# A change to a kernel

A Trainium2 kernel in raw Bass. Each change is traced through the code before it is run; then its result is given, and at the end why.

## The inputs

From the reference program:

~~~python
kernel_name = 'mk_hybrid_d1_jaxref_r8_1ef91c'
~~~

The reference program's inputs, by name, type and shape:

~~~text
L0_attn_a_x: float32 [4, 1024, 128]
L0_attn_a_Wq: float32 [128, 128]
L0_attn_a_Wk: float32 [128, 128]
L0_attn_a_Wv: float32 [128, 128]
L0_attn_a_lambda_params: float32 [4]
L0_attn_a_g1: float32 [128]
L0_attn_a_g2: float32 [8]
L0_attn_a_g3: float32 [128]
L0_attn_a_W1: float32 [128, 128]
L0_attn_a_W2: float32 [128, 128]
L0_attn_b_w_qkv: float32 [384, 128]
L0_attn_b_w_out: float32 [128, 128]
L0_attn_b_b_out: float32 [128]
L0_ffn_gate_w: float32 [32, 128]
L0_ffn_gate_up_w: float32 [32, 128, 128]
L0_ffn_down_w: float32 [32, 128, 64]
~~~

## The kernel

This version passes the check below. Parts that the changes do not touch are left out, as marked.

~~~python
from contextlib import ExitStack
import numpy as np
import concourse.bass as bass
from concourse import mybir
F32 = mybir.dt.float32
F32R = mybir.dt.float32r
BF16 = mybir.dt.bfloat16
I32 = mybir.dt.int32
ALU = mybir.AluOpType
ACT = mybir.ActivationFunctionType
AX_X = mybir.AxisListType.X
P = 128
ROWS, SEQ, D = 4, 1024, 128
T = 4
GT = T * P
G = SEQ // GT
TILES = SEQ // P
H, HD = 16, 8
HALF = HD // 2
NE, ED = 32, 64
TOP = 8
CH = NE * ED // P
MOE = 2 * G
QUARTERS = 4
EACH = CH // QUARTERS
QB = 32
WIN = 64
KW = WIN + QB
HG = P // QB
NB = P // QB
# ... lines 31 to 38 left out
DEEP = 3
LAG = 3
# ... lines 41 to 46 stand in the diff
           "seq_turn", "keys", "queries", "values", "proj")
TURN_OF = {"x_stats": "x_turn", "m_stats": "moe_turn", "s_stats": "seq_turn"}
def ahead(*steps):
    return [(name, n, 1) for name, n in steps]
def own(*steps):
    return [(name, n, 0) for name, n in steps]
# ... lines 53 to 56 left out
PLAN = {
# ... lines 58 to 74 left out
    ("moe", 1): {
# ... lines 76 to 84 left out
        9: own(("s_apply", 0)) + ahead(("wred", 4)),
        10: own(("seq_turn", 0)) + ahead(("h_sum", 0), ("x_add", 0)),
        11: own(("keys", 0)) + ahead(("kvsum", 5)),
        12: own(("values", 0)) + ahead(("wterm", 5)),
# ... lines 89 to 108 stand in the diff
        1: ahead(("kvsum", 6)),
        2: ahead(("wterm", 6)),
        3: own(("m_apply", 3)) + ahead(("wred", 6)),
        4: own(("moe_turn", 3), ("z_hi", 3)) + ahead(("kvsum", 7)),
# ... lines 113 to 124 left out
    ("moe", 3): {
# ... lines 126 to 137 left out
        12: ahead(("mlp1", 1)) + next_but_one(("attend", 0)),
        13: ahead(("mlp2", 1)) + next_but_one(("qscale", 0)),
        14: next_but_one(("kvsum", 0)),
        15: ahead(("m_stats", 1), ("m_rstd", 1)),
# ... lines 142 to 171 stand in the diff
    for row in range(ROWS):
        for stage in PLAN:
            for at in slots_of(stage):
                yield from slot_steps(row, stage, at)
# ... lines 176 to 182 left out
def hybrid_block(nc, x, wqkv_a, lam, g1, g2, g3, w1, w2, wqkv_b, wout, bout, wgate, wg, wu, wd, out):
    x_rows = x.rearrange("(r t p) d -> r p t d", r=ROWS, p=P)
    out_rows = out.rearrange("(r t p) d -> r p t d", r=ROWS, p=P)
    with ExitStack() as ctx:
        def sb(name, shape, dt=F32):
            return ctx.enter_context(nc.sbuf_tensor(name, shape, dt))
        def sem(name):
            return ctx.enter_context(nc.semaphore(name))
# ... lines 191 to 195 left out
        gate_hi, gate_lo = sb("gate_hi", [P, NE * ED], F32R), sb("gate_lo", [P, NE * ED], F32R)
        up_hi, up_lo = sb("up_hi", [P, NE * ED], F32R), sb("up_lo", [P, NE * ED], F32R)
# ... lines 198 to 213 left out
        qkv = sb("qkv", [P, T, 3 * D])
        elu = sb("elu", [P, T, 2 * D])
# ... lines 216 to 223 left out
        attnT = sb("attnT", [P, GT])
        z_hi, z_lo = sb("z_hi", [P, DEEP, GT], F32R), sb("z_lo", [P, DEEP, GT], F32R)
        logits, top, neg_top = sb("logits", [P, T, NE]), sb("top", [P, T, TOP]), sb("neg_top", [P, T])
        expd, replaced = sb("expd", [P, T, NE]), sb("replaced", [P, T, NE])
        top_sum, top_inv = sb("top_sum", [P, T]), sb("top_inv", [P, T])
        comb, combT = sb("comb", [P, T, NE]), sb("combT", [NE, 2, GT])
        comb_dram = nc.dram_tensor("comb_dram", (DEEP, NE, GT), F32, kind="Internal").ap()
        spread_w = sb("spread_w", [P, 2, EACH, GT])
# ... lines 232 to 238 left out
        neg_max, prob_sum, prob_inv = (sb(n, [P, 2, NB * HG]) for n in ("neg_max", "prob_sum", "prob_inv"))
        probs = sb("probs", [P, 2, NB * HG, KW])
        probsT = sb("probsT", [KW, NB, HG * P])
        mixT = sb("mixT", [P, TILES, P])
        mix_part = sb("mix_part", [P, 3, P])
        bank = [ctx.enter_context(nc.psum_tensor(f"bank{i}", [P, 512], F32))[:] for i in range(8)]
        side = bank[SIDE_BANK]
        x_loaded, x_stored = (sem("x_loaded_0"), sem("x_loaded_1")), sem("x_stored")
        attn_a_loaded, small_loaded, down_loaded = sem("attn_a_loaded"), sem("small_loaded"), sem("down_loaded")
        gate_loaded, up_loaded = sem("gate_loaded"), sem("up_loaded")
# ... lines 249 to 255 stand in the diff
        qkv_ready, relu_ready, exp_ready, elu_ready, q_ready = (
            sem("qkv_ready"), sem("relu_ready"), sem("exp_ready"), sem("elu_ready"), sem("q_ready"))
        kv_terms_ready, kv_summed, w_terms_ready, attn_summed = (
            sem("kv_terms_ready"), sem("kv_summed"), sem("w_terms_ready"), sem("attn_summed"))
        squared, tok_summed, head_gain, head_scaled = (
            sem("squared"), sem("tok_summed"), sem("head_gain"), sem("head_scaled"))
        head_rms_ready, tok_rms_ready, gain_ready = sem("head_rms_ready"), sem("tok_rms_ready"), sem("gain_ready")
        attn_ready, attn_added, attn_a_done = sem("attn_ready"), sem("attn_added"), sem("attn_a_done")
        zhi_ready, logits_ready, top_ready, expd_ready = (
            sem("zhi_ready"), sem("logits_ready"), sem("top_ready"), sem("expd_ready"))
        comb_ready, comb_normed, combT_ready, combT_sent = (
            sem("comb_ready"), sem("comb_normed"), sem("combT_ready"), sem("combT_sent"))
        spread_loaded = sem("spread_loaded_even"), sem("spread_loaded_odd")
        gate_ready, up_ready = sem("gate_ready"), sem("up_ready")
        silu_ready, gated_ready, hid_gated = sem("silu_ready"), sem("gated_ready"), sem("hid_gated")
        down_done, y_copied, moe_done = sem("down_done"), sem("y_copied"), sem("moe_done")
        scores_ready, max_ready, probs_ready = sem("scores_ready"), sem("max_ready"), sem("probs_ready")
        inv_ready, probs_normed = sem("inv_ready"), sem("probs_normed")
        probsT_ready, probsT_copied, probsT_copied_act = (
            sem("probsT_ready"), sem("probsT_copied"), sem("probsT_copied_act"))
# ... lines 276 to 282 left out
        def wait(engine, semaphore, count):
            if count > 0:
                engine.wait_ge(semaphore, count)
# ... lines 286 to 289 left out
        def tile(row, i):
            return row * TILES + i
        def starts_stream(row, f):
            return f == G or (row == 0 and f == 0)
        def position(row, f, s):
# ... lines 295 to 303 stand in the diff
                    steps[name](of_row, n)
        def run_ahead(steps, first=0):
            for name, n, row in AHEAD[first:]:
                if name in steps:
                    steps[name](row, n)
        block = ctx.enter_context(nc.Block())
        @block.sync
        def _(sp):
            def load_rows(row, g):
                wait(sp, attn_added, group(row - 1, g) + 1)
                sp.dma_start(x_in[:, T * g:T * g + T], x_rows[row][:, T * g:T * g + T]).then_inc(x_loaded[g], 16)
            load_rows(0, 0)
            load_rows(0, 1)
            for dst, src in attn_a_loads:
                sp.dma_start(dst, src).then_inc(attn_a_loaded, 16)
            sp.dma_start(spread_w[:, 0].rearrange("p c t -> p (c t)"), wg).then_inc(gate_loaded, 16)
            sp.dma_start(spread_w[:, 1].rearrange("p c t -> p (c t)"), wu).then_inc(up_loaded, 16)
            sp.dma_start(down_w[:], wd.rearrange("(c p) d -> p c d", p=P)).then_inc(down_loaded, 16)
            for dst, src in small_loads:
                sp.dma_start(dst, src).then_inc(small_loaded, 16)
            def send_weights(fg):
                sp.wait_ge(combT_ready, fg + 1)
                for loaded in spread_loaded:
                    wait(sp, loaded, 16 * QUARTERS * (fg - 2))
                sp.dma_start(comb_dram[fg % DEEP], combT[:, fg % 2]).then_inc(combT_sent, 16)
                sp.wait_ge(combT_sent, 16 * (fg + 1))
            def spread_quarter(fg, q):
# ... lines 331 to 337 stand in the diff
                                 of_pair[e, EACH * q:EACH * (q + 1)].unsqueeze(0).broadcast_to([ED, EACH, GT]))\
                      .then_inc(spread_loaded[q % 2], 16)
            def send_values(row, g):
                sp.wait_ge(values_ready, group(row, g) + 1)
                if g == 0:
                    for loaded in vals_loaded:
                        wait(sp, loaded, 16 * row * G)
                sp.dma_start(v_dram[WIN + GT * g:WIN + GT * (g + 1)].rearrange("(t p) d -> p t d", p=P),
                             v_tok[:]).then_inc(values_sent, 16)
                sp.wait_ge(values_sent, 16 * (group(row, g) + 2))
            def load_windows(row, pair):
                wait(sp, mix_ready, tile(row, 2 * pair) - 2)
# ... lines 350 to 358 left out
            for row in range(ROWS):
                last = row == ROWS - 1
# ... lines 361 to 386 left out
        def _(pool):
# ... lines 388 to 397 left out
            pool.affine_select(out=ident[:], in_=ident[:], compare_op=ALU.not_equal, fill=1.0, base=0,
                               pattern=[[-1, P]], channel_multiplier=1).then_inc(ident_ready, 1)
# ... lines 400 to 414 stand in the diff
                const(pool.memset(head_bits[:], 1.0))
                const(pool.affine_select(out=head_bits[:], in_=head_bits[:], compare_op=ALU.is_ge, fill=0.0, base=0,
                                         pattern=[[-HG * HD, HG], [-HD, HG]], channel_multiplier=1))
                pool.affine_select(out=head_bits[:], in_=head_bits[:], compare_op=ALU.is_ge, fill=0.0,
# ... lines 419 to 430 stand in the diff
                pool.memset(keysT[:, 0:WIN], 0.0).then_inc(masks_ready, 1)
            def norm_rstd(row, kind, n):
# ... lines 433 to 443 left out
            def attend(row, i):
# ... lines 445 to 452 left out
            def h_rg(row, g):
# ... lines 454 to 458 left out
            def h_pow2(row, g):
# ... lines 460 to 462 left out
            def x_add(row, g):
                pool.wait_ge(attn_ready, group(row, g) + 1)
                wait(pool, moe_done, (row - 1) * MOE + g + 1)
                pool.tensor_tensor(x_mid[:, T * g:T * g + T], x_in[:, T * g:T * g + T], attn_sum[:],
                                   ALU.add).then_inc(attn_added, 1)
            steps = {"w_lo": w_lo, "masks": masks, "attend": attend, "h_rg": h_rg, "h_pow2": h_pow2, "x_add": x_add,
# ... lines 469 to 471 left out
            def hidden(row, f, s):
                n = chunk(row, f, s)
                if s % EACH == 0:
                    k = n // EACH
                    pool.wait_ge(spread_loaded[k % 2], 32 * (k // 2 + 1))
# ... lines 477 to 486 stand in the diff
                    kind, f = stage
                    if kind == "moe":
                        for s in range(CH):
                            hidden(row, f, s)
# ... lines 491 to 500 stand in the diff
                act.wait_ge(lam_step, 1)
                act.activation(lam_exp[:], lam_prod[:], ACT.Exp).then_inc(lam_step, 1)
            def side_product(row, name, n):
                act.wait_ge(side_ready, SIDE_AT[row, name, n] + 1)
            def copy_side(dst, row, name, n):
                side_product(row, name, n)
                act.activation(dst, side, ACT.Copy).then_inc(side_taken, 1)
# ... lines 508 to 517 left out
            def x_turn(row, g):
# ... lines 519 to 525 left out
            def expo(row, g):
                act.wait_ge(side_taken, SIDE_AT[row, "qkv", T * g + T - 1] + 1)
                act.activation(elu[:], elu[:], ACT.Exp, scale=-1.0).then_inc(exp_ready, 1)
            def qscale(row, g):
# ... lines 530 to 534 left out
            def h_sq1(row, g):
                act.wait_ge(attn_summed, tile(row, T * g + T))
                act.activation(squares[:], attn[:, g], ACT.Square).then_inc(squared, 1)
            def h_sq2(row, g):
                act.wait_ge(head_scaled, group(row, g) + 1)
                act.activation(squares[:], attn[:, g], ACT.Square).then_inc(squared, 1)
            def h_gain(row, g):
# ... lines 542 to 548 left out
            def mlp1(row, g):
# ... lines 550 to 554 left out
            def r_copy(row, f):
# ... lines 556 to 560 left out
            def weigh(row, f):
# ... lines 562 to 565 left out
            def cnorm(row, f):
# ... lines 567 to 570 left out
            def weighT(row, f):
# ... lines 572 to 577 left out
            def seq_turn(row, g):
                copy_side(seqT[:, WIN + GT * g:WIN + GT * (g + 1)], row, "seq_turn", g)
            def keys(row, g):
                copy_side(keysT[:, WIN + GT * g:WIN + GT * (g + 1)], row, "keys", g)
            def queries(row, g):
# ... lines 583 to 589 left out
            def values(row, g):
                side_product(row, "values", g)
                wait(act, values_sent, 16 * (group(row, g) + 1) if group(row, g) else 0)
                act.activation(v_tok[:].rearrange("p t d -> p (t d)"), side, ACT.Copy).then_inc(values_ready, 1)
                act.wait_ge(values_ready, group(row, g) + 1)
                act.sem_inc(side_taken, 1)
            def silu(row, f, s):
                n = chunk(row, f, s)
                act.wait_ge(gate_ready, n + 1)
                wait(act, down_done, n - WORK + 1)
                pos = position(row, f, s)
                act.activation(work[:, n % WORK], bank[GATE_BANKS[pos % DEEP]], ACT.Silu).then_inc(silu_ready, 1)
            steps = {"x_apply": lambda row, n: norm_apply(row, "x", n), "m_apply": lambda row, n: norm_apply(row, "m", n),
                     "s_apply": lambda row, n: norm_apply(row, "s", n), "x_turn": x_turn, "qkv": qkv_step, "expo": expo,
# ... lines 604 to 610 stand in the diff
                act.activation(yT[:], bank[Y_BANK], ACT.Copy).then_inc(y_copied, 1)
# ... lines 612 to 627 stand in the diff
                    if kind == "moe":
                        for s in range(CH):
# ... lines 630 to 634 left out
                    else:
                        exponentials(row, 0, 0)
                        exponentials(row, 0, 1)
# ... lines 638 to 654 stand in the diff
            steps_done = [0]
            def step(ins):
# ... lines 657 to 659 left out
            def norm_stats(row, kind, n):
                k = NORM_AT[row, kind, n]
                src = {"x": x_in, "m": x_mid if n < G else xs, "s": xs}[kind]
                if kind == "x":
                    dve.wait_ge(x_loaded[n], 16 * (row + 1))
                elif kind == "s":
                    dve.wait_ge(moe_done, row * MOE + n + 1)
                elif n < G:
                    dve.wait_ge(attn_a_done, group(row, n) + 1)
                else:
                    dve.wait_ge(attn_b_done, group(row, n - G) + 1)
                wait(dve, stats_ready, k)
                wait(dve, z_ready, k - NORM_RING + 1)
                for t in range(T):
                    ins = dve.bn_stats(stats[:, t], src[:, T * (n % G) + t])
                step(ins)
                for t in range(T):
                    ins = dve.bn_aggr(moments[:, k % NORM_RING, t], stats[:, t])
                ins.then_inc(stats_ready, 1)
            def lam_step_coef(row, n):
# ... lines 680 to 682 left out
            def elu_step(row, g):
# ... lines 684 to 686 left out
            def kvsum(row, i):
                dve.wait_ge(kv_terms_ready, tile(row, i) + 1)
                wait(dve, w_terms_ready, tile(row, i))
                dve.tensor_reduce(kv[:].rearrange("p (d e) -> p e d", e=HD),
# ... lines 691 to 700 stand in the diff
                wait(dve, attn_summed, tile(row, i))
                q = elu[:, i % T, 0:D].rearrange("p (h e) -> p h e", e=HD)
                kv_by_d = kv[:].rearrange("p (d e) -> p d e", e=HD)
                dve.tensor_tensor(w_terms[:].rearrange("p (h d e) -> p h d e", h=H, d=HD),
                                  q.unsqueeze(2).broadcast_to([P, H, HD, HD]),
                                  kv_by_d.unsqueeze(1).broadcast_to([P, H, HD, HD]), ALU.mult).then_inc(w_terms_ready, 1)
            def wred(row, i):
# ... lines 708 to 710 left out
            def h_red1(row, g):
# ... lines 712 to 720 left out
            def h_newton1(row, g):
# ... lines 722 to 727 left out
            def h_newton2(row, g):
                step(newton_round())
                newton_round().then_inc(head_rms_ready, 1)
            def h_scale(row, g):
                dve.wait_ge(head_gain, group(row, g) + 1)
                dve.tensor_tensor(attn[:, g], attn[:, g], gain[:], ALU.mult).then_inc(head_scaled, 1)
            def h_red2(row, g):
                dve.wait_ge(squared, 2 * group(row, g) + 2)
                dve.tensor_reduce(tok_ms[:], squares[:], AX_X, ALU.add).then_inc(tok_summed, 1)
            def h_sum(row, g):
# ... lines 738 to 747 left out
            def mlp2(row, g):
                dve.wait_ge(attn_added, group(row, g) + 1)
                add_side(x_mid, x_mid, g, row, "mlp2", g, attn_a_done, group(row, g) + 1)
            def z_lo_step(row, f):
# ... lines 752 to 754 left out
            def top_step(row, f):
# ... lines 756 to 764 left out
            def comb_step(row, f):
# ... lines 766 to 772 left out
                dve.reciprocal(top_inv[:], top_sum[:]).then_inc(comb_ready, 1)
            def y_back(row, f):
                if f < G:
                    wait(dve, x_stored, 16 * row)
# ... lines 777 to 779 left out
            def proj(row, g):
                add_side(xs, xs, g, row, "proj", g, attn_b_done, group(row, g) + 1)
            def gated(row, f, s):
                n = chunk(row, f, s)
                dve.wait_ge(silu_ready, n + 1)
                dve.wait_ge(up_ready, n + 1)
# ... lines 786 to 794 stand in the diff
            dve.tensor_tensor(lam_prod[:], lam_row[:, 0:4:2], lam_row[:, 1:4:2], ALU.mult).then_inc(lam_step, 1)
# ... lines 796 to 802 stand in the diff
            dve.wait_ge(head_mask_ready, 1)
            dve.tensor_scalar(q_mask[:], head_mask[:], Q_SCALE, None, ALU.mult).then_inc(head_mask_ready, 1)
            def maxima(row, i, pair):
                for hg in pair:
                    dve.wait_ge(scores_ready, tile(row, i) * HG + hg + 1)
                    wait(dve, probs_ready, (tile(row, i) - 2) * HG + hg + 1)
# ... lines 809 to 823 stand in the diff
                dve.wait_ge(mix_ready, tile(row, i) + 1)
                mix = bank[6].rearrange("p (b j q) -> p j b q", b=NB, j=HG)
                part = lambda a: a.rearrange("p (b q) -> p b q", q=QB)
                step(dve.tensor_scalar(part(mix_part[:, 0]), mix[:, 0], head_mask[:, 0:1], None, ALU.mult))
                for j in range(1, HG):
                    dst = part(mix_part[:, j]) if j < HG - 1 else part(mixT[:, i])
                    ins = dve.scalar_tensor_tensor(out=dst, in0=mix[:, j], scalar=head_mask[:, j:j + 1],
                                                   in1=part(mix_part[:, j - 1]), op0=ALU.mult, op1=ALU.add)
                    if j < HG - 1:
                        step(ins)
                    else:
                        ins.then_inc(mix_picked, 1)
            for row in range(ROWS):
                for stage in PLAN:
                    kind, f = stage
                    if kind == "moe":
                        for s in range(CH):
                            if row or f or s >= FIRST:
                                gated(row, f, s)
                            run_steps(steps, row, stage, s)
                    else:
# ... lines 845 to 863 stand in the diff
        def _(pe):
            def side_free(row, name, n):
                wait(pe, side_taken, SIDE_AT[row, name, n])
# ... lines 867 to 883 left out
            def mlp1(row, g):
                side_free(row, "mlp1", g)
                pe.matmul(side, w1_w[:], attnT[:], start=True, stop=True).then_inc(side_ready, 1)
            def mlp2(row, g):
# ... lines 888 to 892 left out
            def route(row, f):
# ... lines 894 to 901 left out
            def weighT(row, f):
# ... lines 903 to 907 left out
            def y_back(row, f):
# ... lines 909 to 913 left out
            def keys(row, g):
# ... lines 915 to 919 left out
            def queries(row, g):
# ... lines 921 to 923 left out
            def values(row, g):
# ... lines 925 to 930 left out
            def proj(row, g):
# ... lines 932 to 940 left out
            def gate_up(row, f, s):
                n, pos = chunk(row, f, s), position(row, f, s)
                cols = slice(P * s, P * (s + 1))
# ... lines 944 to 950 stand in the diff
                        pe.wait_ge(freed, n - DEEP + 1)
                    elif f == G and banks[pos] < HG:
                        pe.wait_ge(probs_ready, tile(row, TILES) * HG)
                    elif f == G:
                        for b in (NB - 2, NB - 1):
                            pe.wait_ge(*copied_of(row, TILES - 1, b))
# ... lines 957 to 959 left out
                    pe.matmul(dst, w_lo[:, cols], h, start=False, stop=True).then_inc(ready, 1)
            steps = {"x_turn": lambda row, n: turn(row, "x", n, "x_turn"),
# ... lines 962 to 981 left out
            def score(row, i, pair):
# ... lines 983 to 988 left out
                for hg in pair:
                    if i:
                        pe.wait_ge(probs_ready, (tile(row, i) - 1) * HG + hg + 1)
# ... lines 992 to 994 left out
                for b in range(NB):
                    first = P * i + QB * b
                    for hg in pair:
                        feats = slice(QB * hg, QB * (hg + 1))
                        mm = pe.matmul(bank[hg][:, KW * b:KW * (b + 1)],
                                       qm[feats, i // T, NB * (i % T) + b].rearrange("p j q -> p (j q)"),
                                       keysT[feats, first:first + KW], start=False, stop=(b == NB - 1),
                                       tile_position=(QB * hg, 0), skip_group_check=True)
# ... lines 1003 to 1009 stand in the diff
                    elif tile(row, i):
                        pe.wait_ge(*copied_of(0, tile(row, i) - 1, b + 2))
                    for hg in range(HG):
                        mm = pe.transpose(bank[4 + b % 2][0:KW, P * hg:P * (hg + 1)],
                                          probs[:, i % 2, hg * NB + b], ident[:])
                    mm.then_inc(probsT_ready, 1)
            def mix(row, i):
                pe.wait_ge(vals_loaded[i // 2 % 2], 16 * (tile(row, i) // 4 + 1))
                if i == 0:
                    pe.wait_ge(y_copied, row * MOE + G)
                else:
                    pe.wait_ge(mix_picked, tile(row, i))
                for b in range(NB):
                    pe.wait_ge(*copied_of(row, i, b))
                    for hg in range(HG):
                        feats = slice(QB * hg, QB * (hg + 1))
                        mm = pe.matmul(bank[6][feats, P * b:P * (b + 1)],
                                       vals[:, i // 2 % 2, NB * (i % 2) + b, QB * hg:QB * (hg + 1)],
                                       probsT[:, b, P * hg:P * (hg + 1)], start=True, stop=True,
                                       tile_position=(0, QB * hg))
                mm.then_inc(mix_ready, 1)
            for row in range(ROWS):
                for stage in PLAN:
# ... lines 1033 to 1040 left out
                    else:
# ... lines 1042 to 1044 left out
                        for i in range(TILES):
                            score(row, i, (2, 3))
# ... lines 1047 to 1064 stand in the diff
            for n in range(ROWS * MOE * CH - LAG, ROWS * MOE * CH):
                down(n)
            y_back(ROWS - 1, MOE - 1)
# ... lines 1068 to 1095 left out
~~~

## The check

Each version is built for the chip and then run in the instruction-level simulator with its race detector on. The run must end, and the outputs must be finite and agree with the reference within bounds. A version can fail by a data race, a semaphore race, a deadlock, NaN or inf, wrong values, a read of memory that it has not written, or a refusal by the build. The simulator fills memory that was never written with NaN and refuses most reads of bytes that still belong to an earlier tile. The race detector takes semaphore waits and drains, with what follows from them, as order. Queue order serves between TensorE's matmuls and transposes, except in the row-tile case below; on another engine it does not order a compute instruction's write after an earlier compute instruction's read, whatever the distance. It also counts as data races, when nothing orders them, two engines on one PSUM bank and 32-partition quadrant, reads included; two matmuls from different row tiles of one tiling mode into one bank and quadrant; and two Pool instructions in which different Q7 cores both read or both write the same 16 partitions, the cores being counted from each operand's start partition. A wait on an engine's compute instruction covers its earlier compute instructions. Most reads of SBUF or PSUM bytes last written under another tensor's name are refused, padding included.

## Change 1, to the kernel above

~~~diff
--- before.py
+++ after.py
@@ -41,6 +41,9 @@
 WORK = 4
 EARLY = 2
 NORM_RING = 2
+HOOKS = 3
+ACT_BLOCK = 1
+HALF_BLOCKS = NB * HG // 2
 GATE_BANKS, UP_BANKS = (0, 1, 4), (2, 3, 5)
 Y_BANK, SIDE_BANK = 6, 7
 IN_SIDE = ("x_turn", "qkv", "attnT", "mlp1", "mlp2", "moe_turn", "route", "weighT", "y_back",
@@ -89,20 +92,22 @@
         13: own(("queries", 0)) + ahead(("wred", 5)),
     },
     ("attn", 0): {
-        0: own(("y_back", 1), ("s_stats", 1)),
-        1: own(("s_rstd", 1)),
-        2: own(("s_apply", 1)) + ahead(("attend", 6)),
-        3: own(("seq_turn", 1)),
-        4: own(("keys", 1)),
-        5: own(("queries", 1)),
-        6: own(("values", 1)) + ahead(("attend", 7)),
-        10: own(("proj", 0), ("m_stats", 2)),
-        11: own(("m_rstd", 2)),
-        12: own(("m_apply", 2)),
-        13: own(("moe_turn", 2), ("z_hi", 2), ("z_lo", 2)),
-        14: own(("route", 2), ("r_copy", 2), ("top", 2)),
-        15: own(("weigh", 2), ("comb", 2)),
-        16: own(("cnorm", 2), ("weighT", 2)),
+        0: own(("y_back", 1)),
+        1: own(("s_stats", 1), ("s_rstd", 1)),
+        2: own(("s_apply", 1)),
+        4: own(("seq_turn", 1)) + ahead(("attend", 6)),
+        6: own(("keys", 1)),
+        7: own(("queries", 1)),
+        9: own(("values", 1)),
+        10: ahead(("attend", 7)),
+        16: own(("proj", 0), ("m_stats", 2)),
+        17: own(("m_rstd", 2)),
+        18: own(("m_apply", 2)),
+        20: own(("moe_turn", 2), ("z_hi", 2), ("z_lo", 2)),
+        21: own(("route", 2), ("r_copy", 2), ("top", 2)),
+        22: own(("weigh", 2)),
+        23: own(("comb", 2)),
+        24: own(("cnorm", 2), ("weighT", 2)),
     },
     ("moe", 2): {
         0: own(("proj", 1), ("m_stats", 3), ("m_rstd", 3)),
@@ -142,30 +147,49 @@
     },
 }
 FIRST = 3
+FIRST_PLAN = {
+    0: own(("attnT", 1), ("mlp1", 1)) + ahead(("attend", 0)),
+    2: own(("mlp2", 1)) + ahead(("kvsum", 0)),
+    3: own(("m_stats", 1), ("m_rstd", 1)) + ahead(("wterm", 0)),
+    4: ahead(("wred", 0), ("attend", 1), ("x_stats", 1), ("x_rstd", 1)),
+    5: own(("m_apply", 1)),
+    6: own(("moe_turn", 1), ("z_hi", 1)) + ahead(("kvsum", 1)),
+    7: own(("z_lo", 1)) + ahead(("wterm", 1), ("x_apply", 1)),
+    8: own(("route", 1), ("r_copy", 1), ("top", 1)) + ahead(("attend", 2)),
+    9: ahead(("wred", 1), ("x_turn", 1)) + own(("weigh", 1)),
+    10: own(("comb", 1)) + ahead(("kvsum", 2)),
+    11: own(("cnorm", 1)) + ahead(("qkv", 4), ("wterm", 2), ("attend", 3)),
+    12: own(("weighT", 1)) + ahead(("wred", 2)),
+    13: ahead(("qkv", 5), ("kvsum", 3)),
+    14: ahead(("qkv", 6), ("wterm", 3)),
+    15: ahead(("wred", 3), ("h_sq1", 0), ("h_red1", 0)),
+}
 AHEAD = own(
-    ("x_stats", 0), ("x_rstd", 0), ("x_apply", 0), ("x_stats", 1), ("w_hi", 0), ("x_rstd", 1), ("w_lo", 0), ("x_turn", 0),
-    ("qkv", 0), ("qkv", 1), ("x_apply", 1), ("qkv", 2), ("qkv", 3), ("lam", 0), ("expo", 0), ("elu", 0), ("attend", 0),
-    ("qscale", 0), ("attend", 1), ("x_turn", 1), ("kvsum", 0), ("wterm", 0), ("wred", 0), ("qkv", 4), ("attend", 2),
-    ("kvsum", 1), ("wterm", 1), ("wred", 1), ("qkv", 5), ("attend", 3), ("kvsum", 2), ("wterm", 2), ("wred", 2),
-    ("qkv", 6), ("kvsum", 3), ("wterm", 3), ("wred", 3), ("h_sq1", 0), ("h_red1", 0), ("qkv", 7), ("expo", 1),
-    ("h_newton1", 0), ("h_newton2", 0), ("h_rg", 0), ("elu", 1), ("attend", 4), ("h_scale", 0), ("qscale", 1),
-    ("h_sq2", 0), ("h_red2", 0), ("h_pow2", 0), ("kvsum", 4), ("attend", 5), ("h_gain", 0), ("wterm", 4), ("h_sum", 0),
-    ("x_add", 0), ("attnT", 0), ("wred", 4), ("attend", 6), ("mlp1", 0), ("kvsum", 5), ("mlp2", 0), ("m_stats", 0),
-    ("m_rstd", 0), ("wterm", 5), ("wred", 5), ("attend", 7), ("m_apply", 0), ("kvsum", 6), ("moe_turn", 0), ("z_hi", 0),
-    ("z_lo", 0), ("masks", 0), ("route", 0), ("r_copy", 0), ("early", 0), ("wterm", 6), ("wred", 6), ("top", 0),
-    ("weigh", 0), ("kvsum", 7), ("early", 1), ("comb", 0), ("cnorm", 0), ("weighT", 0), ("early", 2), ("wterm", 7),
-    ("wred", 7), ("h_sq1", 1), ("h_red1", 1), ("h_newton1", 1), ("h_newton2", 1), ("h_rg", 1), ("h_scale", 1),
-    ("h_sq2", 1), ("h_red2", 1), ("h_pow2", 1)) + ahead(("x_stats", 0), ("x_rstd", 0)) + own(
-    ("h_gain", 1), ("h_sum", 1), ("x_add", 1), ("attnT", 1)) + ahead(("x_apply", 0)) + own(
-    ("mlp1", 1), ("mlp2", 1), ("m_stats", 1), ("m_rstd", 1)) + ahead(
-    ("x_turn", 0), ("qkv", 0), ("qkv", 1), ("qkv", 2), ("qkv", 3), ("expo", 0), ("elu", 0), ("qscale", 0),
-    ("attend", 0), ("kvsum", 0))
+    ("masks", 0), ("x_stats", 0), ("x_rstd", 0), ("masks", 1), ("x_apply", 0), ("x_stats", 1), ("w_hi", 0), ("x_rstd", 1),
+    ("w_lo", 0), ("w_hi", 1), ("w_lo", 1), ("x_turn", 0), ("qkv", 0), ("qkv", 1), ("x_apply", 1), ("qkv", 2), ("qkv", 3),
+    ("lam", 0), ("expo", 0), ("elu", 0), ("attend", 0), ("qscale", 0), ("attend", 1), ("x_turn", 1), ("kvsum", 0),
+    ("wterm", 0), ("wred", 0), ("qkv", 4), ("attend", 2), ("kvsum", 1), ("wterm", 1), ("wred", 1), ("qkv", 5),
+    ("attend", 3), ("masks", 2), ("kvsum", 2), ("wterm", 2), ("wred", 2), ("qkv", 6), ("kvsum", 3), ("wterm", 3),
+    ("wred", 3), ("h_sq1", 0), ("h_red1", 0), ("qkv", 7), ("expo", 1), ("h_newton1", 0), ("h_newton2", 0), ("h_rg", 0),
+    ("h_scale", 0), ("h_sq2", 0), ("elu", 1), ("qscale", 1), ("h_red2", 0), ("h_pow2", 0), ("attend", 4), ("h_gain", 0),
+    ("kvsum", 4), ("h_sum", 0), ("x_add", 0), ("attnT", 0), ("wterm", 4), ("wred", 4), ("attend", 5), ("mlp1", 0),
+    ("kvsum", 5), ("wterm", 5), ("attend", 6), ("mlp2", 0), ("wred", 5), ("attend", 7), ("m_stats", 0),
+    ("m_rstd", 0)) + ahead(("x_stats", 0), ("x_rstd", 0)) + own(
+    ("kvsum", 6), ("m_apply", 0), ("wterm", 6), ("wred", 6), ("kvsum", 7), ("moe_turn", 0), ("z_hi", 0)) + ahead(
+    ("x_apply", 0)) + own(
+    ("z_lo", 0), ("wterm", 7), ("wred", 7), ("route", 0), ("r_copy", 0), ("h_sq1", 1), ("top", 0)) + ahead(
+    ("x_turn", 0)) + own(("weigh", 0), ("early", 0)) + ahead(("qkv", 0)) + own(
+    ("h_red1", 1), ("h_newton1", 1), ("comb", 0), ("cnorm", 0), ("weighT", 0), ("early", 1), ("h_newton2", 1),
+    ("h_rg", 1)) + ahead(("qkv", 1)) + own(("early", 2), ("h_scale", 1), ("h_sq2", 1)) + ahead(("qkv", 2)) + own(
+    ("h_red2", 1), ("h_pow2", 1), ("h_gain", 1), ("h_sum", 1), ("x_add", 1), ("lead", 0)) + ahead(("qkv", 3)) + own(
+    ("lead", 1), ("lead", 2)) + ahead(("expo", 0), ("elu", 0), ("qscale", 0))
 def slot_steps(row, stage, at):
-    for name, n, rows in PLAN[stage].get(at, []):
+    plan = FIRST_PLAN if row == 0 and stage == ("moe", 0) else PLAN[stage]
+    for name, n, rows in plan.get(at, []):
         if 0 <= row + rows < ROWS:
             yield row + rows, name, n
 def slots_of(stage):
-    return range(CH) if stage[0] == "moe" else range(2 * TILES + 1)
+    return range(CH) if stage[0] == "moe" else range(HOOKS * TILES + 1)
 def every_step():
     for name, n, row in AHEAD:
         yield row, name, n
@@ -249,7 +273,8 @@
         pool_const, ident_ready, masks_ready = sem("pool_const"), sem("ident_ready"), sem("masks_ready")
         lam_step, qkv_w_ready, bits_ready, head_mask_ready = (
             sem("lam_step"), sem("qkv_w_ready"), sem("bits_ready"), sem("head_mask_ready"))
-        hi_ready, lo_ready, router_ready = sem("hi_ready"), sem("lo_ready"), sem("router_ready")
+        hi_ready, router_ready = sem("hi_ready"), sem("router_ready")
+        gate_lo_ready, up_lo_ready = sem("gate_lo_ready"), sem("up_lo_ready")
         vector_step, pool_step = sem("vector_step"), sem("pool_step")
         side_ready, side_taken = sem("side_ready"), sem("side_taken")
         stats_ready, rstd_ready, z_ready = sem("stats_ready"), sem("rstd_ready"), sem("z_ready")
@@ -295,9 +320,9 @@
             since = f - G if f >= G else (f + MOE - G if row else f)
             return since * CH + s
         def copied_of(row, i, b):
-            last = b == NB - 1
-            return ((probsT_copied_act, tile(row, i) + 1) if last else
-                    (probsT_copied, tile(row, i) * (NB - 1) + b + 1))
+            if b == ACT_BLOCK:
+                return probsT_copied_act, tile(row, i) + 1
+            return probsT_copied, tile(row, i) * (NB - 1) + (b if b > ACT_BLOCK else b + 1)
         def run_steps(steps, row, stage, at):
             for of_row, name, n in slot_steps(row, stage, at):
                 if name in steps:
@@ -331,7 +356,7 @@
                 k = fg * QUARTERS + q
                 wait(sp, hid_gated, (k - 1) * EACH)
                 if k < 2:
-                    sp.wait_ge(lo_ready, k + 1)
+                    sp.wait_ge((gate_lo_ready, up_lo_ready)[k], 1)
                 of_pair = comb_dram[fg % DEEP].rearrange("(c e) t -> e c t", e=2)
                 for e in range(2):
                     sp.dma_start(spread_w[ED * e:ED * (e + 1), q % 2],
@@ -400,15 +425,15 @@
             const(pool.memset(ones_col[:], 1.0))
             const(pool.memset(minus_half[:], -0.5))
             const(pool.memset(ones_row[:], 1.0))
-            def split_low(low, stage, high, loaded, k):
-                pool.wait_ge(loaded, 16)
-                pool.wait_ge(hi_ready, k)
-                pool.tensor_tensor(low[:], spread_w[:, stage].rearrange("p c t -> p (c t)"), high[:],
-                                   ALU.subtract).then_inc(lo_ready, 1)
             def w_lo(row, n):
-                split_low(gate_lo, 0, gate_hi, gate_loaded, 1)
-                split_low(up_lo, 1, up_hi, up_loaded, 2)
+                if n == 0:
+                    pool.wait_ge(gate_loaded, 16)
+                    pool.wait_ge(hi_ready, 1)
+                    pool.tensor_tensor(gate_lo[:], spread_w[:, 0].rearrange("p c t -> p (c t)"), gate_hi[:],
+                                       ALU.subtract).then_inc(gate_lo_ready, 1)
             def masks(row, n):
+                (mask_identity, mask_first, mask_rest)[n]()
+            def mask_identity():
                 const(pool.memset(ident_bf[:], 0.0))
                 const(pool.affine_select(out=ident_bf[:], in_=ident_bf[:], compare_op=ALU.not_equal, fill=1.0, base=0,
                                          pattern=[[-1, P]], channel_multiplier=1))
@@ -419,12 +444,18 @@
                                    base=HD - 1, pattern=[[HG * HD, HG], [HD, HG]],
                                    channel_multiplier=-1).then_inc(bits_ready, 1)
                 const(pool.memset(window[:], 0.0))
-                for j in range(HG):
+            def mask_rows(groups):
+                for j in groups:
                     rows = window[QB * j:QB * (j + 1)]
                     const(pool.affine_select(out=rows, in_=rows, compare_op=ALU.is_gt, fill=NEG, base=0,
                                              pattern=[[0, 2], [0, NB], [1, KW]], channel_multiplier=-1))
                     const(pool.affine_select(out=rows, in_=rows, compare_op=ALU.is_ge, fill=NEG, base=WIN,
                                              pattern=[[0, 2], [0, NB], [-1, KW]], channel_multiplier=1))
+            def mask_first():
+                mask_rows((0,))
+            def mask_rest():
+                pool.wait_ge(kv_terms_ready, T)
+                mask_rows(range(1, HG))
                 for b in range(WIN // QB):
                     const(pool.memset(window[:, 0, b, 0:WIN - QB * b], NEG))
                 const(pool.memset(vals[0:WIN, 0, 0], 0.0))
@@ -477,10 +508,12 @@
                 pool.wait_ge(gated_ready, n + 1)
                 pool.tensor_tensor(work[:, n % WORK], work[:, n % WORK],
                                    spread_w[:, n // EACH % 2, s % EACH], ALU.mult).then_inc(hid_gated, 1)
-            def normalise(row, i):
-                pool.wait_ge(inv_ready, tile(row, i) + 1)
-                pr = probs[:, i % 2]
-                pool.tensor_tensor(pr, pr, prob_inv[:, i % 2].unsqueeze(2).broadcast_to([P, NB * HG, KW]),
+            def normalise(row, i, half):
+                count = 2 * tile(row, i) + half + 1
+                pool.wait_ge(inv_ready, count)
+                part = slice(half * HALF_BLOCKS, (half + 1) * HALF_BLOCKS)
+                pr = probs[:, i % 2, part]
+                pool.tensor_tensor(pr, pr, prob_inv[:, i % 2, part].unsqueeze(2).broadcast_to([P, HALF_BLOCKS, KW]),
                                    ALU.mult).then_inc(probs_normed, 1)
             for row in range(ROWS):
                 for stage in PLAN:
@@ -491,10 +524,12 @@
                             run_steps(steps, row, stage, s)
                     else:
                         for i in range(TILES):
-                            normalise(row, i)
-                            run_steps(steps, row, stage, 2 * i)
-                            run_steps(steps, row, stage, 2 * i + 1)
-                        run_steps(steps, row, stage, 2 * TILES)
+                            normalise(row, i, 0)
+                            run_steps(steps, row, stage, HOOKS * i)
+                            run_steps(steps, row, stage, HOOKS * i + 1)
+                            normalise(row, i, 1)
+                            run_steps(steps, row, stage, HOOKS * i + 2)
+                        run_steps(steps, row, stage, HOOKS * TILES)
         @block.scalar
         def _(act):
             def lam_step_exp(row, n):
@@ -604,7 +639,7 @@
                      "qscale": qscale, "h_sq1": h_sq1, "h_sq2": h_sq2, "h_gain": h_gain, "attnT": attnT_step,
                      "mlp1": mlp1, "z_hi": z_hi_step, "r_copy": r_copy, "weigh": weigh, "cnorm": cnorm,
                      "weighT": weighT, "seq_turn": seq_turn, "keys": keys, "queries": queries, "values": values,
-                     "lam": lam_step_exp, "early": lambda row, n: silu(row, 0, n)}
+                     "lam": lam_step_exp, "lead": lambda row, n: silu(row, 0, n)}
             run_ahead(steps)
             def y_copy(fg):
                 act.wait_ge(down_done, (fg + 1) * CH)
@@ -612,16 +647,17 @@
             def exponentials(row, i, hg):
                 act.wait_ge(max_ready, tile(row, i) * HG + hg + 1)
                 wait(act, probsT_ready, (tile(row, i) - 1) * NB)
-                wait(act, inv_ready, tile(row, i) - 1)
+                wait(act, inv_ready, 2 * (tile(row, i) - 1))
                 for b in range(NB):
                     m = hg * NB + b
                     a = act.activation(probs[:, i % 2, m], bank[hg][:, b * KW:(b + 1) * KW], ACT.Exp,
                                        bias=neg_max[:, i % 2, m:m + 1], accum_out=prob_sum[:, i % 2, m:m + 1])
                 a.then_inc(probs_ready, 1)
-            def turned_last(row, i):
+            def turned_block(row, i):
                 wait(act, mix_ready, tile(row, i))
-                act.wait_ge(probsT_ready, (tile(row, i) + 1) * NB)
-                act.activation(probsT[:, NB - 1], bank[4 + (NB - 1) % 2][0:KW, :], ACT.Copy).then_inc(probsT_copied_act, 1)
+                act.wait_ge(probsT_ready, tile(row, i) * NB + ACT_BLOCK + 1)
+                act.activation(probsT[:, ACT_BLOCK], bank[4 + ACT_BLOCK % 2][0:KW, :], ACT.Copy)\
+                   .then_inc(probsT_copied_act, 1)
             for row in range(ROWS):
                 for stage in PLAN:
                     kind, f = stage
@@ -638,17 +674,18 @@
                         y_copy(row * MOE + G - 1)
                         for i in range(TILES):
                             exponentials(row, i, 2)
+                            if i:
+                                turned_block(row, i - 1)
                             exponentials(row, i, 3)
+                            run_steps(steps, row, stage, HOOKS * i)
                             if i + 1 < TILES:
                                 exponentials(row, i + 1, 0)
-                            if i:
-                                turned_last(row, i - 1)
-                            run_steps(steps, row, stage, 2 * i)
+                            run_steps(steps, row, stage, HOOKS * i + 1)
                             if i + 1 < TILES:
                                 exponentials(row, i + 1, 1)
-                            run_steps(steps, row, stage, 2 * i + 1)
-                        run_steps(steps, row, stage, 2 * TILES)
-                        turned_last(row, TILES - 1)
+                            run_steps(steps, row, stage, HOOKS * i + 2)
+                        run_steps(steps, row, stage, HOOKS * TILES)
+                        turned_block(row, TILES - 1)
             y_copy(ROWS * MOE - 1)
         @block.vector
         def _(dve):
@@ -691,10 +728,14 @@
                                   kv_terms[:, i % 2].rearrange("p (e d h) -> p e d h", e=HD, d=HD), AX_X,
                                   ALU.add).then_inc(kv_summed, 1)
             def w_hi(row, n):
-                dve.wait_ge(gate_loaded, 16)
-                dve.tensor_copy(gate_hi[:], spread_w[:, 0].rearrange("p c t -> p (c t)")).then_inc(hi_ready, 1)
-                dve.wait_ge(up_loaded, 16)
-                dve.tensor_copy(up_hi[:], spread_w[:, 1].rearrange("p c t -> p (c t)")).then_inc(hi_ready, 1)
+                dve.wait_ge((gate_loaded, up_loaded)[n], 16)
+                dve.tensor_copy((gate_hi, up_hi)[n][:],
+                                spread_w[:, n].rearrange("p c t -> p (c t)")).then_inc(hi_ready, 1)
+            def w_lo(row, n):
+                if n == 1:
+                    dve.wait_ge(hi_ready, 2)
+                    dve.tensor_tensor(up_lo[:], spread_w[:, 1].rearrange("p c t -> p (c t)"), up_hi[:],
+                                      ALU.subtract).then_inc(up_lo_ready, 1)
             def wterm(row, i):
                 dve.wait_ge(q_ready, group(row, i // T) + 1)
                 dve.wait_ge(kv_summed, tile(row, i) + 1)
@@ -786,9 +827,9 @@
                 dve.tensor_tensor(work[:, n % WORK], work[:, n % WORK], bank[UP_BANKS[position(row, f, s) % DEEP]],
                                   ALU.mult).then_inc(gated_ready, 1)
             steps = {"x_stats": lambda row, n: norm_stats(row, "x", n), "m_stats": lambda row, n: norm_stats(row, "m", n),
-                     "s_stats": lambda row, n: norm_stats(row, "s", n), "lam": lam_step_coef, "elu": elu_step, "w_hi": w_hi, "kvsum": kvsum, "wterm": wterm, "wred": wred,
+                     "s_stats": lambda row, n: norm_stats(row, "s", n), "lam": lam_step_coef, "elu": elu_step, "w_hi": w_hi, "w_lo": w_lo, "kvsum": kvsum, "wterm": wterm, "wred": wred,
                      "h_red1": h_red1, "h_newton1": h_newton1, "h_newton2": h_newton2, "h_scale": h_scale, "h_red2": h_red2, "h_sum": h_sum, "mlp2": mlp2,
-                     "z_lo": z_lo_step, "top": top_step, "comb": comb_step, "y_back": y_back, "proj": proj, "early": lambda row, n: gated(row, 0, n)}
+                     "z_lo": z_lo_step, "top": top_step, "comb": comb_step, "y_back": y_back, "proj": proj, "lead": lambda row, n: gated(row, 0, n)}
             norm_stats(0, "x", 0)
             dve.wait_ge(attn_a_loaded, 16 * len(attn_a_loads))
             dve.tensor_scalar(qkv_a_w[:], qkv_a_w[:], g1_col[:, 0:1], None, ALU.mult).then_inc(qkv_w_ready, 1)
@@ -796,7 +837,7 @@
             step(dve.tensor_copy(router_hi[:], router_w[:]))
             dve.tensor_tensor(router_lo[:], router_w[:], router_hi[:], ALU.subtract).then_inc(router_ready, 1)
             step(dve.tensor_scalar(g2_row[:], g2_row[:], 1.0 - LAMBDA_INIT, None, ALU.mult))
-            run_ahead(steps, 1)
+            run_ahead(steps, 2)
             dve.wait_ge(bits_ready, 1)
             dve.tensor_reduce(head_mask[:], head_bits[:].rearrange("p g j -> p j g"), AX_X, ALU.add)\
                .then_inc(head_mask_ready, 1)
@@ -809,15 +850,14 @@
                     dve.tensor_reduce(neg_max[:, i % 2, hg * NB:(hg + 1) * NB],
                                       bank[hg][:, 0:NB * KW].rearrange("p (b k) -> p b k", k=KW),
                                       AX_X, ALU.max, negate=True).then_inc(max_ready, 1)
-            def invert(row, i):
-                dve.wait_ge(probs_ready, (tile(row, i) + 1) * HG)
-                wait(dve, probs_normed, tile(row, i) - 1)
-                dve.reciprocal(prob_inv[:, i % 2], prob_sum[:, i % 2]).then_inc(inv_ready, 1)
+            def invert(row, i, half):
+                dve.wait_ge(probs_ready, tile(row, i) * HG + HG // 2 * (half + 1))
+                wait(dve, probs_normed, 2 * (tile(row, i) - 2) + half + 1)
+                part = slice(half * HALF_BLOCKS, (half + 1) * HALF_BLOCKS)
+                dve.reciprocal(prob_inv[:, i % 2, part], prob_sum[:, i % 2, part]).then_inc(inv_ready, 1)
             def turned(row, i, blocks):
                 wait(dve, mix_ready, tile(row, i))
                 for b in blocks:
-                    if b == NB - 1:
-                        continue
                     dve.wait_ge(probsT_ready, tile(row, i) * NB + b + 1)
                     dve.tensor_copy(probsT[:, b], bank[4 + b % 2][0:KW, :]).then_inc(probsT_copied, 1)
             def pick(row, i):
@@ -845,19 +885,22 @@
                         maxima(row, 0, (0, 1))
                         for i in range(TILES):
                             maxima(row, i, (2, 3))
+                            invert(row, i, 0)
                             if i:
-                                turned(row, i - 1, (0, 1))
+                                turned(row, i - 1, (0,))
+                            run_steps(steps, row, stage, HOOKS * i)
+                            if i > 1:
+                                pick(row, i - 2)
                             if i + 1 < TILES:
                                 maxima(row, i + 1, (0, 1))
+                            run_steps(steps, row, stage, HOOKS * i + 1)
+                            invert(row, i, 1)
                             if i:
                                 turned(row, i - 1, (2, 3))
-                            invert(row, i)
-                            run_steps(steps, row, stage, 2 * i)
-                            if i:
-                                pick(row, i - 1)
-                            run_steps(steps, row, stage, 2 * i + 1)
-                        run_steps(steps, row, stage, 2 * TILES)
-                        turned(row, TILES - 1, range(NB))
+                            run_steps(steps, row, stage, HOOKS * i + 2)
+                        run_steps(steps, row, stage, HOOKS * TILES)
+                        pick(row, TILES - 2)
+                        turned(row, TILES - 1, (0, 2, 3))
                         pick(row, TILES - 1)
             y_back(ROWS - 1, MOE - 1)
         @block.tensor
@@ -944,7 +987,8 @@
                 ring = (row * MOE + f) % DEEP
                 h, l = z_hi[:, ring], z_lo[:, ring]
                 if n == 0:
-                    pe.wait_ge(lo_ready, 2)
+                    pe.wait_ge(gate_lo_ready, 1)
+                    pe.wait_ge(up_lo_ready, 1)
                 for w_hi, w_lo, banks, freed, ready in ((gate_hi, gate_lo, GATE_BANKS, silu_ready, gate_ready),
                                                         (up_hi, up_lo, UP_BANKS, gated_ready, up_ready)):
                     if pos >= DEEP:
@@ -1003,7 +1047,7 @@
                         if b == NB - 1:
                             mm.then_inc(scores_ready, 1)
             def turn_probs(row, i, blocks):
-                pe.wait_ge(probs_normed, tile(row, i) + 1)
+                pe.wait_ge(probs_normed, 2 * (tile(row, i) + 1))
                 for b in blocks:
                     if b >= 2:
                         pe.wait_ge(*copied_of(row, i, b - 2))
@@ -1047,18 +1091,20 @@
                             if i == 0:
                                 down(end - 2)
                                 down(end - 1)
+                            if i > 1:
+                                mix(row, i - 2)
+                            run_steps(steps, row, stage, HOOKS * i)
                             if i:
                                 turn_probs(row, i - 1, (0, 1))
                             if i + 1 < TILES:
                                 score(row, i + 1, (0, 1))
+                            run_steps(steps, row, stage, HOOKS * i + 1)
                             if i:
                                 turn_probs(row, i - 1, (2, 3))
-                            run_steps(steps, row, stage, 2 * i)
-                            if i:
-                                mix(row, i - 1)
-                            run_steps(steps, row, stage, 2 * i + 1)
+                            run_steps(steps, row, stage, HOOKS * i + 2)
+                        mix(row, TILES - 2)
                         gate_up(row, G, 0)
-                        run_steps(steps, row, stage, 2 * TILES)
+                        run_steps(steps, row, stage, HOOKS * TILES)
                         gate_up(row, G, 1)
                         turn_probs(row, TILES - 1, range(NB))
                         mix(row, TILES - 1)
~~~

### Trace

1. Hunks in order.
 - Constants: HOOKS 3, ACT_BLOCK 1, HALF_BLOCKS 8.
 - ("attn", 0) slots spread over 25 hooks. FIRST_PLAN serves row 0 of ("moe", 0). AHEAD is reordered and split into "early" and "lead".
 - lo_ready becomes gate_lo_ready and up_lo_ready.
 - copied_of is recounted. The SP quarter wait is renamed.
 - Pool: w_lo keeps the gate half, masks come in three parts, normalise comes in halves.
 - ACT: the "lead" name, the inv_ready count doubled, block 1 copied instead of block 3, a new loop order.
 - DVE: w_hi in two, w_lo for up, run_ahead from 2, invert in halves, pick two tiles behind.
 - PE: gate_up waits, probs_normed doubled, mix two tiles behind.

2. Weight split. Does each low half see finished data? DVE copies gate_hi and up_hi, and hi_ready goes 1, 2. Pool subtracts after hi_ready 1 and gate_loaded. DVE w_lo(1) waits hi_ready 2. The Trainium skill says a same-engine read-after-write on VectorE needs a semaphore, and `dve.wait_ge(hi_ready, 2)` is one. SP overwrites stage 0 after gate_lo_ready, which follows the gate_hi read, and stage 1 after up_lo_ready, which covers the earlier DVE read. PE waits for both names before chunk 0. The output stays F32R with F32 inputs, as before. Closed.

3. run_ahead(steps, 2): AHEAD[0] is ("masks", 0), absent from the DVE dict. AHEAD[1] is ("x_stats", 0), issued explicitly. AHEAD[2] is ("masks", 1), also absent. Nothing is lost or doubled.

4. Masks. mask_rest waits kv_terms_ready 4. On Pool, attend 0 to 3 precede ("masks", 2), and none of the printed waits needs masks_ready first. mask_first covers group 0 and range(1, HG) covers 1 to 3. bits_ready comes in part 0, and masks_ready comes only after everything.

5. Is AHEAD complete? Row 0: qkv 0..7, attend 0..7, kvsum, wterm and wred 0..7 are all present, and h_* appears once per group. attnT(1), mlp1(1), mlp2(1) and m_stats(1) move to FIRST_PLAN slots 0 to 3. m_rstd, m_apply, moe_turn, z_hi, z_lo, route, r_copy, top, weigh, comb, cnorm and weighT follow in dependency order. Row 1 gets qkv 0..6 and attend 0..3. SIDE_AT is taken from every_step, and the engines walk the same sequence.

6. Norm ring: row 0 x0 k=0, x1 k=1, m0 k=2, row 1 x0 k=3, m1 k=4, row 1 x1 k=5. k=3 needs z_ready 2, k=4 needs 3 (m_apply 0 is earlier), and k=5 needs 4 (row 1 x_apply 0 is earlier). The applies run in order k3, k4 (slot 5), k5 (slot 7). The ring holds.

7. Row 1 x_stats(0) now precedes comb(0) on DVE. It needs x_loaded[0] at 32, whose load waits attn_added 1, from x_add(0), earlier. Does SP issue that load before send_weights(0)? If it came after, combT_ready would wait on DVE: a cycle. The SP row loop is left out, so this stays an open risk without printed evidence.

8. early and lead: PE fills chunks 0, 1, 2 into banks 0/2, 1/3, 4/5. silu and gated run for the same three later. The three fit WORK=4, and `s >= FIRST` skips them in the loop. pos < DEEP takes no bank wait, and each bank gets a single chunk. Closed.

9. copied_of: DVE increments three times per tile in order 0, 2, 3. The formula gives 3t+1 for b=0, 3t+2 for b=2, 3t+3 for b=3. Block 1 gives ACT count t+1. PE block 2 waits block 0 (bank 4) and block 3 waits block 1 (bank 5). The next tile's block 0 waits 3t+2 and its block 1 waits 3t+3. ACT block 1 waits probsT_ready 4t+2. Bank 5 therefore alternates between PE and one reader, ACT or DVE. Before the block 3 write, ACT has finished. After turn_probs of tile 7, gate_up at pos 2 waits blocks 2 and 3. No bank collision.

10. probsT reuse: both copiers wait mix_ready ≥ t, so mix(t-1) has finished. In PE trip i the order is mix(i-2), then turn_probs(i-1, (0,1)). The wait for tile i-1 asks for mixes through i-2. Satisfied with no cycle. mix(i-2) waits mix_picked i-2, that is pick(i-3), in DVE trip i-1. Ends: mix(6) after the loop, pick(6), then turned(7), mix(7), pick(7).

11. Halves. invert(i,0) waits 4i+2 exponentials and invert(i,1) waits 4i+4. inv_ready is 2i+1, then 2i+2, which matches the Pool counts. The WAR wait 2(i-2)+half+1 names the same half two tiles back; at i=2 the values are 1 and 2. PE waits 2(i+1). Blocks 0..7 are hg 0 and 1, exactly what the first two groups fill. exponentials(i+1,0) waits inv_ready 2i and probsT_ready 4i, both complete through tile i-1.

12. Deadlock: ACT exp(i+1,0) needs PE turn_probs(i-1, (2,3)), which lies behind PE hook 3i+1, while the ACT hook 3i+1 comes later. Does any such slot make PE wait for ACT of the same slot? Slot 4 has one side product (seq_turn), whose z comes from slot 2. Slot 7 has queries, after keys at 6. Slot 16 has proj, after values at 9. Slots 1, 10 and 22 have no side product. No cycle.

13. ACT turned_block(i-1) precedes ACT hook 3i, but PE turn_probs follows PE hook 3i. Slot 6 keys needs seq_turn taken at 4, slot 9 values needs queries taken at 7, slot 21 route needs slot 20. Slot 18 has only m_apply. DVE turned(6,(0,)) before hook 21 needs PE route only, and top waits r_copy after ACT exp(7,3), whose maxima are already issued. Closed.

14. proj(0) at slot 16 is in trip 5. pick(3) is in DVE trip 5 before hook 16, fed by mix(3) at the head of PE trip 5. turned(4,(0,)) precedes that pick, and its PE transpose also precedes PE hook 16. Good.

15. Keys and values: score(4, (0,1)) is in trip 3, after slots 6 and 7. Tile 3 reads keysT up to column 384+96+96=576, where group 1 begins, so there is no overlap. values(1) is at slot 9 in trip 3, and mix(4) is in trip 6. load_windows pair 2 waits two mixes, done by trip 3. Attend 6 and 7 find kvsum 4 and 5 finished.

16. Weighing: every recount agrees with its increments. The riskiest new access is the ACT copy of block 1 from bank 5, closed by `tile(row, i) * NB + ACT_BLOCK + 1` and PE's copied_of wait before block 3. The remaining doubt is the unseen SP order in step 7. The forecast is a pass.

Verdict before the run: it passes the check (chance of passing: 77 in 100).

### Result

The version passed the check. It also gave the right result on a Trainium2 chip.

## Why change 1 passed

A near version failed with a data race:

~~~text
RaceCondition: Serialization hazard (Pool instruction with Q7 core 2 reading SBUF partitions 32-47 then Pool instruction with Q7 core 0 reading SBUF partitions 32-47): the earlier instruction is Pool instruction #31 and engine Pool is only synchronized with Pool instructions through #29 when the current instruction issues; two Q7 cores both reading, or both writing, the same 16 SBUF partitions at the same time can corrupt data and hang the Pool engine (seen on trn2 hardware). Make the Pool engine wait for the earlier instruction's completion before it issues the current one.
Earlier instruction:
[cut]
~~~

From that version to this one:

~~~diff
--- before.py
+++ after.py
@@ -455,4 +455,5 @@
                 mask_rows((0,))
             def mask_rest():
+                pool.wait_ge(kv_terms_ready, T)
                 mask_rows(range(1, HG))
                 for b in range(WIN // QB):
~~~

The easiest place to break was the hand-over on Pool from `("attend", 3)` to `("masks", 2)`. `mask_rest` starts with `mask_rows(range(1, HG))`, whose first operand is `window[QB * j:QB * (j + 1)]` with j = 1, that is partitions 32-63. The cores are counted from the operand's start, so core 0 reads partitions 32-47. A full-height Pool instruction reads those partitions with core 2.

The near version lacks only `pool.wait_ge(kv_terms_ready, T)`. Its message names exactly that pair, core 2 then core 0 on 32-47, with Pool synchronised through #29 and the earlier instruction at #31. That instruction is likely in `attend`, whose body is left out. With T = 4 the wait asks for the fourth `kv_terms_ready`, likely raised by attend 3. A wait on an engine's compute instruction covers its earlier compute instructions.

The rule comes from the check and the message. The Trainium skill's GPSIMD page agrees that consecutive Pool instructions are no barrier between cores.

Before the change, `masks` was one piece. `const(...)` steps on ident_bf and window stood ahead of the row selects, and they likely wait for completion (body left out). Splitting the function removed that lead-in for groups 1 to 3. `mask_first` keeps start partition 0, so its cores match those of full-height operands. The halves, block counts and mix lag also recount correctly.

The trace in hindsight. Steps 8 to 15 carry the pass for the attention pipeline and hold on recount. The Q7 hazard was missed: step 4 records "mask_rest waits kv_terms_ready 4" without asking what it protects, and step 16 names another access as riskiest.

Step 2, "F32R with F32 inputs": false, `up_hi` is F32R; only `spread_w` is F32.

Step 3, "AHEAD[2] is ("masks", 1)": false, AHEAD[2] is `("x_rstd", 0)` and AHEAD[3] is `("masks", 1)`. Both names are absent from the DVE steps; starting at 2 still loses nothing, since AHEAD[0] is absent from the DVE dict and AHEAD[1] is issued explicitly.

Step 5 rests on the left-out construction of SIDE_AT, and step 7 on the left-out SP order. The result shows that no deadlock arises from step 7's doubt.

To carry over. When a Pool function is split or moved, check each operand that starts at a nonzero partition against the Pool instructions now ahead of it. If different Q7 cores both read or both write the same 16 partitions, look for a completion wait or an explicit drain between them.
